# A change to a kernel

A Trainium2 kernel in raw Bass. Each change is traced through the code before it is run; then its result is given, and at the end why.

## The inputs

From the reference program:

~~~python
kernel_name = 'mk_audio_tower_d2_tok_audfeat1024_r4_a8d014'
~~~

The reference program's inputs, by name, type and shape:

~~~text
x: float32 [64, 32, 125]
L0_tok_W: float32 [256, 512]
L0_attn_W_qkv: float32 [256, 4096]
L0_attn_W_out: float32 [2048, 256]
L0_ffn_router_w: float32 [256, 8]
L0_ffn_w1: float32 [8, 256, 704]
L0_ffn_v1: float32 [8, 256, 704]
L0_ffn_w2: float32 [8, 704, 256]
L0_ffn_bias: float32 [256]
L1_attn_w_attn: float32 [256, 768]
L1_attn_b_attn: float32 [768]
L1_attn_la_attn: float32 [256, 16]
L1_attn_lb_attn: float32 [16, 768]
L1_attn_w_proj: float32 [256, 256]
L1_attn_b_proj: float32 [256]
L1_attn_la_proj: float32 [256, 16]
L1_attn_lb_proj: float32 [16, 256]
L1_attn_kv_scale: float32 []
L1_attn_kv_zero_point: float32 []
L1_ffn_W1: float32 [1024, 256]
L1_ffn_b1: float32 [1024]
L1_ffn_W2: float32 [256, 1024]
L1_ffn_b2: float32 [256]
~~~

## The kernel

This version passes the check below. Parts that the changes do not touch are left out, as marked.

~~~python
from contextlib import ExitStack
import concourse.bass as bass
from concourse import mybir
F32 = mybir.dt.float32
BF16 = mybir.dt.bfloat16
I32 = mybir.dt.int32
U32 = mybir.dt.uint32
ALU = mybir.AluOpType
ACT = mybir.ActivationFunctionType
AX = mybir.AxisListType
RMAX = bass.bass_isa.ReduceOp.max
P = 128
B, S, D = 64, 15, 256
T = B * S
NC = 2
TC = T // NC
GRP = 4 * S
NG = T // GRP
GC = NG // NC
GP = 64
NT = T // 120
DK = D // P
KT_TOK = 512 // P
NPAIR = 8
HD0 = 64
NE, F = 8, 704
WE_COLS = DK * 2 * F + 6 * D
W2_AT = DK * 2 * F
EPS = 1e-5
MAGIC = 1.5 * 2.0 ** 23
TOPK = 2
NH1, HD1 = 16, 16
NU = NT // 2
LORA, LORA_SCALE = 16, 2.0
H1 = 1024
HM = H1 // P
HALF = P // 2
NHALF = (TOPK * T) // HALF + NE
# ... lines 39 to 45 stand in the diff
    ctx = ExitStack()
    with ctx:
        def sb(name, shape, dt=F32):
            return ctx.enter_context(nc.sbuf_tensor(name, shape, dt))
        def sem(name):
            return ctx.enter_context(nc.semaphore(name))
        ps = ctx.enter_context(nc.psum_tensor("ps", [P, 8, 512], F32))
        h = sb("h", [P, DK, T])
        hn_flat = sb("hn", [P, DK * NG * GP])
        hn = hn_flat[:, :].rearrange("p (k g t) -> p k g t", k=DK, g=NG)
        hn_dense = hn_flat[:, 0:DK * T].rearrange("p (k t) -> p k t", k=DK)
        ident = sb("ident", [P, P])
        mean_w = sb("mean_w", [P, P])
        eps = sb("eps", [P, 1])
        rstd = sb("rstd", [TT, NC, 4])
        probe = sb("probe", [1, 12])
        experts = sb("experts", [P, NE, WE_COLS])
        arena = sb("arena", [P, 12352])
        def cut(n0, n):
            return arena[:, n0:n0 + n]
        QT_AT, KT_AT, PT_AT, V_AT, OT_AT, S_AT = 0, 2048, 2880, 3840, 5888, 7808
        MASK_AT, WQKV_AT, WOUT_AT = 9856, 10816, 11840
        xp = cut(0, 3840).rearrange("p (c k t) -> p c k t", c=NC, k=KT_TOK)
        w_tok = cut(S_AT, 1024).rearrange("p (k d) -> p k d", k=KT_TOK)
        pe_sb = sb("pe_sb", [P, DK, S])
        ln_parts = cut(V_AT, 3840).rearrange("p (c w k t) -> p c w k t", c=NC, w=2, k=DK)
        ln_xc, ln_sq = ln_parts[:, :, 0, :, :], ln_parts[:, :, 1, :, :]
        qT = cut(QT_AT, 2048).rearrange("p (g h q) -> p g h q", g=NG, h=2)
        kT = cut(KT_AT, 480)
        pT = cut(PT_AT, 960).rearrange("p (g q) -> p g q", g=GC)
        vB = cut(V_AT, 1024).rearrange("p (g d) -> p g d", g=NG)
        oT = cut(OT_AT, 1920).rearrange("p (r t) -> p r t", r=2)
        sc = cut(S_AT, 2048).rearrange("p (c g r k) -> p c g r k", c=NC, g=GC, r=2)
        mask0 = cut(MASK_AT, 960).rearrange("p (n r k) -> p n r k", n=NPAIR, r=2)
        w_qkv = cut(WQKV_AT, 1024).rearrange("p (k n) -> p k n", k=DK)
        w_out = cut(WOUT_AT, 512).rearrange("p (r n) -> p r n", r=2)
        stat0 = sb("stat0", [P, NC, 3, GC * 2])
        hs = nc.dram_tensor("hs", (T, D), F32, kind="Internal").ap()
        ys = nc.dram_tensor("ys", (TOPK * T + NSLOT * P, D), F32, kind="Internal").ap()
        hn_rows = cut(0, 2048).rearrange("p (t d) -> p t d", t=NT)
        x_in_sb = cut(2048, 512).rearrange("p (b d) -> p b d", b=2)
        x_T = cut(2560, 512).rearrange("p (b k s) -> p b k s", b=2, k=DK)
        hid = cut(3072, 2 * F).rearrange("p (b f) -> p b f", b=2)
# ... lines 89 to 96 stand in the diff
            return arena[0:rows, 6528 + n0:6528 + n0 + n]
# ... lines 98 to 105 stand in the diff
        ends = small(424, 8)
        begins = small(432, 8)
        slot = small(440, 64).rearrange("p (t e) -> p t e", t=NT)
        picked = small(504, 256).rearrange("p (w n t e) -> p w n t e", w=2, n=TOPK, t=NT)
        slots_f = small(760, 16)
        ended = small(776, NHALF * NE).rearrange("p (s e) -> p s e", e=NE)
        expert_f = small(1080, NHALF)
# ... lines 113 to 137 stand in the diff
        lora_att_a, lora_att_b = arena[0:LORA, 512:768], arena[0:LORA, 768:1536]
        lora_proj_a, lora_proj_b = arena[0:LORA, 1536:1792], arena[0:LORA, 1792:2048]
        small1 = cut(12160, 80)
        b_qk, b_proj, b_up, b_down = small1[:, 0:4], small1[:, 4:6], small1[:, 6:14], small1[:, 14:16]
        kv_scale, kv_zero, parity, mask1 = small1[:, 16:17], small1[:, 17:18], small1[:, 18:20], small1[:, 20:80]
        wide = experts[:, :, :].rearrange("p e n -> p (e n)")
        def lay(n0, n):
            return wide[:, n0:n0 + n]
        q1 = lay(4096, 2048).rearrange("p (f g t) -> p f g t", f=DK, g=NG)
        k1 = lay(6144, 3840).rearrange("p (r f t) -> p r f t", r=2, f=DK)
        kq = lay(9984, 1920).rearrange("p (c f t) -> p c f t", c=NC, f=DK)
        v1 = lay(11904, 2048).rearrange("p (t n) -> p t n", t=NT)
        v1B = lay(13952, 4096).rearrange("p (g n d) -> p g n d", g=NG, n=NH1 // 2)
        sc1_parts = [lay(18048, 4096), cut(6528, 4096)]
        sc1 = [part.rearrange("p (b j a r k) -> p b j a r k", b=2, j=4, a=4, r=2) for part in sc1_parts]
        sc1_rows = [part.rearrange("p (b n k) -> p b n k", b=2, k=GP) for part in sc1_parts]
        pT1 = lay(22144, 4096).rearrange("p (b a n q) -> p b a n q", b=2, a=2, n=NH1 // 2)
# ... lines 155 to 159 left out
        stat1 = cut(3840, 384).rearrange("p (u s n) -> p u s n", u=NU, s=3)
# ... lines 161 to 170 left out
        pe_in, ident_in, mask0_in = sem("pe_in"), sem("ident_in"), sem("mask0_in")
        wqkv_in, wout_in, expert_in = sem("wqkv_in"), sem("wout_in"), sem("expert_in")
        out_done = sem("out_done")
        ones_set, hn_zeroed, blocks_zeroed = sem("ones_set"), sem("hn_zeroed"), sem("blocks_zeroed")
        q_zeroed = sem("q_zeroed")
        tok_done, h_added = sem("tok_done"), sem("h_added")
        ln_mean, ln_xc_set, ln_sq_set = sem("ln_mean"), sem("ln_xc_set"), sem("ln_sq_set")
        ln_var, ln_sd_set, ln_rs_set, hn_set = sem("ln_var"), sem("ln_sd_set"), sem("ln_rs_set"), sem("hn_set")
        ln_spread = sem("ln_spread")
        qk_done, qk_copied, v_done = sem("qk_done"), sem("qk_copied"), sem("v_done")
        v_copied = [sem("v_copied0"), sem("v_copied1")]
        s_done, s_masked, s_max, s_less = sem("s_done"), sem("s_masked"), sem("s_max"), sem("s_less")
        exp_done, sum_done, rec_done, prob_set = sem("exp_done"), sem("sum_done"), sem("rec_done"), sem("prob_set")
        t_done, pt_copied, pv_done, ot_copied = sem("t_done"), sem("pt_copied"), sem("pv_done"), sem("ot_copied")
        wo_done = sem("wo_done")
        pv_begun, scores_begun = sem("pv_begun"), sem("scores_begun")
        route_in, route_const_in, rows_stored = sem("route_in"), sem("route_const_in"), sem("rows_stored")
# ... lines 188 to 193 stand in the diff
        x_turned, x_copied = sem("x_turned"), sem("x_copied")
        up_done, gelu_done, hid_set = sem("up_done"), sem("gelu_done"), sem("hid_set")
        hid_turned, hidT_a, hidT_b = sem("hid_turned"), sem("hidT_a"), sem("hidT_b")
        down_done, y_copied = sem("down_done"), sem("y_copied")
        up_staged, down_staged = sem("up_staged"), sem("down_staged")
        got = [sem(f"got{c}") for c in range(NC)]
        att1_in, small1_in, bv_in, ffn1_in = sem("att1_in"), sem("small1_in"), sem("bv_in"), sem("ffn1_in")
        lora_done, lora_added, lay_zeroed = sem("lora_done"), sem("lora_added"), sem("lay_zeroed")
        late_zeroed = sem("late_zeroed")
        proj1_done, qk1_copied, k1_step, k1_set = (
            sem("proj1_done"), sem("qk1_copied"), sem("k1_step"), sem("k1_set"))
        v1_done, v1_biased, v1_step, v1_copied = sem("v1_done"), sem("v1_biased"), sem("v1_step"), sem("v1_copied")
        inv_set = sem("inv_set")
        s1_done, s1_masked, s1_max, s1_less = sem("s1_done"), sem("s1_masked"), sem("s1_max"), sem("s1_less")
        s1_less_pool, prob1_last = sem("s1_less_pool"), sem("prob1_last")
        exp1_done, sum1_done, rec1_done, prob1_set = sem("exp1_done"), sem("sum1_done"), sem("rec1_done"), sem("prob1_set")
        t1_done, pt1_copied, pv1_done, ot1_copied = sem("t1_done"), sem("pt1_copied"), sem("pv1_done"), sem("ot1_copied")
# ... lines 211 to 238 left out
        def keep_warm(pe, n, b=7):
            for _ in range(n):
                pe.matmul(bank(b, P), mean_w[:, :], mean_w[:, :], start=True, stop=True)
# ... lines 242 to 249 left out
        def ln_dve_center(dve, l, c, wait_h):
            wait_h(dve, c)
            dve.wait_ge(ln_mean, 2 * l + c + 1)
            dve.tensor_tensor(ln_xc[:, c, :, :], h[:, :, c * TC:(c + 1) * TC],
                              bank(4 + c).unsqueeze(1).broadcast_to([P, DK, TC]), ALU.subtract).then_inc(ln_xc_set, 1)
# ... lines 255 to 257 left out
        def ln_dve_scale(dve, l, c):
# ... lines 259 to 261 left out
            for k in range(DK):
                norm_out = (hn_dense[:, k, c * TC:(c + 1) * TC].rearrange("p (g t) -> p g t", g=GC) if l % 2
                            else hn[:, k, c * GC:(c + 1) * GC, 0:GRP])
                i = dve.tensor_tensor(norm_out,
                                      ln_xc[:, c, k, :].rearrange("p (g t) -> p g t", g=GC),
                                      bank(6 + c).rearrange("p (g t) -> p g t", g=GC), ALU.mult)
# ... lines 268 to 290 left out
        def _(sp):
# ... lines 292 to 319 left out
            sp.dma_start(route_const, a["route_const"]).then_inc(route_const_in, 16)
            sp.dma_start(dump_row, a["dump_row"]).then_inc(route_const_in, 16)
# ... lines 322 to 330 left out
            sp.dma_start(cut(0, 512), a["w_proj"]).then_inc(att1_in, 16)
            sp.dma_start(arena[0:LORA, 512:2048], a["lora"]).then_inc(att1_in, 16)
            sp.dma_start(small1, a["small1"]).then_inc(small1_in, 16)
            for b in range(2):
                sp.wait_ge(y_stored[b], 16 * ((NSLOT + 1 - b) // 2))
            for c in range(NC):
                for n in range(TOPK):
                    r0 = n * T + c * TC
                    sp.dma_start(y_got[0:TT, n, 4 * c:4 * c + 4, :],
                                 ys[r0:r0 + TC, :].rearrange("(t p) d -> p t d", p=TT)).then_inc(got[c], 16)
            sp.wait_ge(down_done, NSLOT)
# ... lines 342 to 350 left out
        def _(pe):
            pe.wait_ge(ones_set, 3)
            keep_warm(pe, 12)
# ... lines 354 to 366 left out
            keep_warm(pe, 4, 0)
            for c in range(NC):
                ln_pe_var(pe, 0, c)
                keep_warm(pe, 4, 0)
# ... lines 371 to 482 left out
                for t in range(4 * c, 4 * c + 4):
                    for k in range(DK):
                        mm = pe.matmul(ps[0:TT, 4, t * NE:(t + 1) * NE], hn_dense[:, k, t * TT:(t + 1) * TT],
                                       router[:, k, :], start=(k == 0), stop=(k == DK - 1))
                mm.then_inc(logits_done, 1)
            def turn_normed(c):
                pe.wait_ge(hn_set, 2 + c + 1)
                for t in range(4 * c, 4 * c + 4):
                    for k in range(DK):
                        mm = pe.transpose(ps[0:TT, t // 2, (t % 2) * D + k * P:(t % 2) * D + (k + 1) * P],
                                          hn_dense[:, k, t * TT:(t + 1) * TT], ident[:, :])
                    if t % 2:
                        mm.then_inc(rows_turned, 1)
            ln_pe_var(pe, 1, 1)
            turn_normed(0)
            ln_pe_spread(pe, 1, 1)
            pe.wait_ge(route_in, 32)
# ... lines 500 to 505 stand in the diff
                      start=True, stop=False, skip_group_check=True)
            for t in range(NT):
# ... lines 508 to 524 stand in the diff
                    mm = pe.transpose(ps[:, 7, k * P:(k + 1) * P], x_in_sb[:, b, k * P:(k + 1) * P], ident[:, :])
                mm.then_inc(x_turned, 1)
            def up(t, b, e, banks, both=True):
                if both:
                    pe.wait_ge(up_staged, 2 * t + banks[0] // 2 + 1)
                for j in banks:
                    for k in range(DK):
                        mm = pe.matmul(ps[0:HALF, j, 0:FH], x_T[:, b, k, 0:HALF],
                                       experts[:, e, k * 2 * F + j * FH:k * 2 * F + (j + 1) * FH],
                                       start=(k == 0), stop=(k == DK - 1))
                        if both:
                            mm = pe.matmul(ps[HALF:P, j, 0:FH], x_T[:, b, k, HALF:P], up_b[:, k, j * FH:(j + 1) * FH],
                                           start=(k == 0), stop=(k == DK - 1))
                    mm.then_inc(up_done, 1)
            def expert_at(t):
                return pe.value_load(expert_of[0:1, bass.ds(2 * t, 1)], min_val=0, max_val=NE - 1)
            def turn_hidden(t, b, first=False):
                pe.wait_ge(hid_set, 2 * t + 2)
# ... lines 543 to 587 left out
            with pe.Fori(1, NSLOT // 2) as u:
                expert_tile(u, 0)
                expert_tile(u, 1)
            expert_tile(NSLOT // 2, 0, at=3)
            turn_hidden(NSLOT - 1, 0)
            down(NSLOT - 1, 0, both=False)
# ... lines 594 to 600 left out
            keep_warm(pe, 16)
            pe.wait_ge(lora_added, 1)
            for t in range(NT):
                if t == 4:
                    keep_warm(pe, 8)
# ... lines 606 to 612 left out
            keep_warm(pe, 4, 0)
            for c in range(NC):
                ln_pe_var(pe, 2, c)
                keep_warm(pe, 4, 0)
# ... lines 617 to 686 left out
            keep_warm(pe, 12)
            scores1(2)
            keep_warm(pe, 14)
            scores1(3)
            for u in range(NU):
                if u == 2:
                    pe.wait_ge(s1_masked, NU)
                    keep_warm(pe, 16, 0)
# ... lines 695 to 706 left out
            keep_warm(pe, 4, 0)
            for c in range(NC):
                ln_pe_var(pe, 3, c)
                keep_warm(pe, 4, 0)
# ... lines 711 to 713 left out
            keep_warm(pe, 4, 0)
            pe.wait_ge(x_all, 1)
            keep_warm(pe, 13, 0)
# ... lines 717 to 727 left out
            for n in range(2, 5):
                pe.wait_ge(hid_range, 2 * n)
                keep_warm(pe, 16, 0)
            pe.wait_ge(hid_range, 10)
            keep_warm(pe, 2, 0)
            pe.wait_ge(hid_all, 1)
            keep_warm(pe, 13, 0)
# ... lines 735 to 744 left out
        def _(act):
# ... lines 746 to 820 left out
            act.wait_ge(route_step, LOGITS_LESS)
            act.activation(prob, prob, ACT.Exp).then_inc(route_exp, 1)
# ... lines 823 to 849 left out
            with act.Fori(1, NSLOT // 2) as u:
                expert_tile(2 * u, 0)
                expert_tile(2 * u + 1, 1)
            expert_tile(NSLOT - 1, 0, at=3)
            copy_hidden(NSLOT - 1, 0)
# ... lines 855 to 946 left out
        def _(dve):
# ... lines 948 to 951 left out
            for c in range(NC):
                for m in range(DK):
                    dve.wait_ge(tok_done, 2 * c + m + 1)
                    dve.tensor_tensor(h[:, m, c * TC:(c + 1) * TC].rearrange("p (b s) -> p b s", s=S),
                                      bank(2 * c + m).rearrange("p (b s) -> p b s", s=S),
                                      pe_sb[:, m, :].unsqueeze(1).broadcast_to([P, TC // S, S]),
                                      ALU.add).then_inc(h_added, 1)
# ... lines 959 to 967 left out
            def mask_and_max(i, c, first):
# ... lines 969 to 974 left out
                for r in range(2):
                    dve.wait_ge(s_done, 2 * n + r + 1)
                    dve.tensor_tensor(
                        sc[:, c, :, r, 0:GRP], bank(2 + r).rearrange("p (g k) -> p g k", g=GC),
                        mask0[:, i, r, :].unsqueeze(1).broadcast_to([P, GC, GRP]), ALU.add).then_inc(s_masked, 1)
                dve.wait_ge(s_masked, 2 * n + 2)
                dve.tensor_reduce(stat0[:, c, 0, :], rows(c), AX.X, ALU.max).then_inc(s_max, 1)
                dve.wait_ge(s_max, n + 1)
                dve.tensor_tensor(rows(c), rows(c), stat(c, 0), ALU.subtract).then_inc(s_less, 1)
            def sums(i, c):
                n = 2 * i + c
                dve.wait_ge(exp_done, n + 1)
                dve.tensor_reduce(stat0[:, c, 1, :], rows(c), AX.X, ALU.add).then_inc(sum_done, 1)
# ... lines 988 to 999 left out
            def add_out(i, c, last=False):
                n = 2 * i + c
                for m in range(DK):
                    dve.wait_ge(wo_done, 2 * n + m + 1)
                    part = h[:, m, c * TC:(c + 1) * TC]
                    dve.tensor_tensor(part, bank(2 * c + m if last else 4 + m), part, ALU.add).then_inc(h_added, 1)
# ... lines 1006 to 1028 left out
            ln_dve_invert(dve, 1, 1)
            ln_dve_scale(dve, 1, 1)
            steps = 0
            def step(ins):
                nonlocal steps
                steps += 1
                ins.then_inc(route_step, 1)
                dve.wait_ge(route_step, steps)
            def over(x, axis, shape):
                return x.unsqueeze(axis).broadcast_to(shape)
            dve.wait_ge(logits_done, NC)
            logits = ps[0:TT, 4, 0:NT * NE].rearrange("p (t e) -> p t e", t=NT)
            dve.wait_ge(route_const_in, 32)
            step(dve.tensor_reduce(top, logits, AX.X, ALU.max))
            step(dve.tensor_tensor(prob, logits, over(top, 2, [TT, NT, NE]), ALU.subtract))
            assert steps == LOGITS_LESS
            dve.wait_ge(route_exp, 1)
# ... lines 1046 to 1062 stand in the diff
            step(dve.tensor_scalar(n_tiles, n_tiles, MAGIC, MAGIC, ALU.add, ALU.subtract))
            step(dve.tensor_tensor(ends_by, over(n_tiles, 1, [TT, NE, NE]), upto, ALU.mult))
            step(dve.tensor_reduce(ends, ends_by, AX.X, ALU.add))
            step(dve.tensor_tensor(begins, ends, n_tiles, ALU.subtract))
            step(dve.scalar_tensor_tensor(slot, over(begins, 1, [TT, NT, NE]), float(HALF),
                                          ps[0:TT, 5, 0:NT * NE].rearrange("p (t e) -> p t e", t=NT),
                                          ALU.mult, ALU.add))
            step(dve.tensor_tensor(picked[:, 0], pick, over(slot, 1, [TT, TOPK, NT, NE]), ALU.mult))
            step(dve.tensor_reduce(slots_f, picked[:, 0], AX.X, ALU.add))
# ... lines 1072 to 1100 stand in the diff
                for m in range(DK):
                    part = h[:, m, c * TC:(c + 1) * TC]
                    dve.scalar_tensor_tensor(part, bank(2 * c + m), moe_bias[:, m:m + 1], part,
                                             ALU.add, ALU.add).then_inc(h_moe, 1)
            def gate_values(t, b):
                for j in range(2):
                    dve.wait_ge(gelu_done, 2 * t + j + 1)
                    dve.wait_ge(up_done, 4 * t + j + 3)
                    part = hid[:, b, j * FH:(j + 1) * FH]
                    dve.tensor_tensor(part, bank(2 + j, FH), part, ALU.mult).then_inc(hid_set, 1)
            def copy_turned(t, b):
                dve.wait_ge(hid_turned, 2 * t + 2)
                dve.tensor_copy(hid_T[:, b, 4, :], ps[:, 5, 0:P])
                dve.tensor_copy(hid_T[0:F - 5 * P, b, 5, :], ps[0:F - 5 * P, 5, P:2 * P]).then_inc(hidT_b, 1)
            def copy_y(u, b, first=False):
                dve.wait_ge(down_done, 2 * u + b + 1)
                if not first:
                    dve.wait_ge(y_stored[b], 16 * u)
                dve.tensor_scalar(y_sb[:, b, :], bank(6, D), slot_gate[:, bass.ds(2 * u + b, 1)], None, ALU.mult)\
# ... lines 1120 to 1126 left out
            def second_expert(t):
                return dve.value_load(expert_of[0:1, bass.ds(2 * t + 1, 1)], min_val=0, max_val=NE - 1)
            def expert_tile(u, b, at=2):
                t = 2 * u + b
                if at > 0:
                    copy_turned(t - 1, 1 - b)
                if at != 3:
                    e = second_expert(t + 1)
                    stage_up(t + 1, 0, e)
                gate_values(t, b)
                if at != 3:
                    stage_up(t + 1, 1, e)
                if at > 0:
                    copy_y(u + b - 1, 1 - b, at == 1)
            dve.wait_ge(experts_set, 1)
            dve.wait_ge(rows_out_set, 1)
            dve.wait_ge(expert_in, 16 * NE)
# ... lines 1144 to 1150 stand in the diff
            expert_tile(1, 1)
            with dve.Fori(2, NSLOT // 2) as u:
                expert_tile(u, 0)
                expert_tile(u, 1)
            expert_tile(NSLOT // 2, 0, at=3)
            copy_turned(NSLOT - 1, 0)
            copy_y(NSLOT // 2, 0)
            dve.wait_ge(lora_done, 1)
            for k in range(DK):
                for n in range(2):
                    part = w_att[:, k, n * 384:(n + 1) * 384]
                    dve.scalar_tensor_tensor(part, ps[:, 2 * k + n, 0:384], LORA_SCALE, part, ALU.mult, ALU.add)
                i = dve.scalar_tensor_tensor(w_proj[:, k, :], bank(4 + k, D), LORA_SCALE, w_proj[:, k, :],
                                             ALU.mult, ALU.add)
            i.then_inc(lora_added, 1)
            dve.wait_ge(small1_in, 16)
            dve.wait_ge(down_done, NSLOT)
            dve.memset(hn[:, :, :, GRP:GP], 0.0)
            dve.reciprocal(inv_scale, kv_scale).then_inc(inv_set, 1)
            dve.tensor_scalar(b_q, b_qk[:, 0:2], HD1 ** -0.5, None, ALU.mult).then_inc(inv_set, 1)
            for t in range(NT):
                dve.wait_ge(got[t // 4], 16 * TOPK)
                row = y_got[0:TT, 0, t, :]
                dve.tensor_tensor(row, row, y_got[0:TT, 1, t, :], ALU.add).then_inc(y_mixed, 1)
# ... lines 1175 to 1182 left out
            for w, wide_w in enumerate((w_up, w_down)):
                dve.tensor_reduce(q_stat[:, w:w + 1], wide_w, AX.X, ALU.max, apply_absolute_value=True).then_inc(w_max, 1)
            def to_levels(x, steps, n):
                for s1, s2, op0, op1 in ((inv_scale, kv_zero, ALU.mult, ALU.add), (0.0, 255.0, ALU.max, ALU.min),
                                         (MAGIC, MAGIC, ALU.add, ALU.subtract),
                                         (kv_zero, kv_scale, ALU.subtract, ALU.mult)):
                    dve.tensor_scalar(x, x, s1, s2, op0, op1).then_inc(steps, 1)
                    n += 1
                    dve.wait_ge(steps, n)
            def bias_values1(c):
                for n in range(2):
                    dve.wait_ge(v1_done, 2 * c + n + 1)
                    dve.tensor_tensor(v1[:, 4 * c + 2 * n:4 * c + 2 * n + 2, :],
                                      ps[:, 4 + 2 * n, :].rearrange("p (t n) -> p t n", t=2),
                                      b_v.unsqueeze(1).broadcast_to([P, 2, D]), ALU.add).then_inc(v1_biased, 1)
# ... lines 1198 to 1207 left out
            def mask_and_max1(u):
# ... lines 1209 to 1213 left out
                for j in range(4):
                    i = dve.tensor_tensor(
                        sc1_rows[u // 2][:, u % 2, 8 * j:8 * j + 8, 0:GRP],
                        bank(j).rearrange("p (n k) -> p n k", n=8),
                        mask1.unsqueeze(1).broadcast_to([P, 8, GRP]), ALU.add)
                i.then_inc(s1_masked, 1)
                dve.wait_ge(s1_masked, u + 1)
                dve.tensor_reduce(stat1[:, u, 0, :], rows1(u), AX.X, ALU.max).then_inc(s1_max, 1)
                if u not in (1, 2):
                    dve.wait_ge(s1_max, u + 1)
                    dve.tensor_tensor(rows1(u), rows1(u), stats1(u, 0), ALU.subtract).then_inc(s1_less, 1)
            def sums1(u):
                dve.wait_ge(exp1_done, u + 1)
                dve.tensor_reduce(stat1[:, u, 1, :], rows1(u), AX.X, ALU.add).then_inc(sum1_done, 1)
# ... lines 1228 to 1246 left out
            dve.tensor_tensor(rows1(NU - 1), rows1(NU - 1), stats1(NU - 1, 2), ALU.mult).then_inc(prob1_last, 1)
            dve.wait_ge(w_all, 1)
            dve.tensor_scalar(q_stat[:, 4:6], q_stat[:, 2:4], 1.0 / 127.0, 1e-8, ALU.mult, ALU.max).then_inc(w_step, 1)
# ... lines 1250 to 1252 left out
            for w, wide_w in enumerate((w_up, w_down)):
                dve.tensor_scalar(wide_w, wide_w, q_stat[:, 6 + w:7 + w], MAGIC, ALU.mult, ALU.add).then_inc(w_step, 1)
# ... lines 1255 to 1257 left out
            for c in range(NC):
                for m in range(DK):
                    dve.wait_ge(out1_done, 2 * c + m + 1)
                    part = h[:, m, c * TC:(c + 1) * TC]
                    dve.scalar_tensor_tensor(part, bank(2 * c + m), b_proj[:, m:m + 1], part, ALU.add, ALU.add)\
# ... lines 1263 to 1265 left out
            for c in range(NC):
                ln_dve_invert(dve, 3, c)
                dve.wait_ge(ln_spread, 6 + c + 1)
                for k in range(DK):
                    n = 2 * c + k
                    dve.tensor_tensor_reduce(hn_dense[:, k, c * TC:(c + 1) * TC], ln_xc[:, c, k, :], bank(6 + c),
                                             1.0, -3e38, ALU.mult, ALU.max,
                                             accum_out=q_stat[:, 12 + n:13 + n]).then_inc(hn_set, 1)
                for k in range(DK):
                    n = 2 * c + k
                    dve.wait_ge(hn_set, 6 + n + 1)
                    dve.tensor_reduce(q_stat[:, 16 + n:17 + n], hn_dense[:, k, c * TC:(c + 1) * TC], AX.X, ALU.min,
                                      negate=True).then_inc(x_range, 1)
            def levels(at, all_reduced, step_sem, inv_sem, factor, w):
# ... lines 1280 to 1288 left out
                then(dve.tensor_scalar(col(2), col(0), col(1), 255e-8, ALU.add, ALU.max))
                then(dve.reciprocal(col(3), col(2)))
                dve.tensor_scalar(col(4), col(3), 255.0, None, ALU.mult).then_inc(inv_sem, 1)
                dve.wait_ge(inv_sem, 1)
                then(dve.tensor_scalar(col(5), col(1), col(4), MAGIC, ALU.mult, ALU.add))
                then(dve.tensor_scalar(col(5), col(5), MAGIC, MAGIC + 255.0, ALU.max, ALU.min))
                then(dve.tensor_scalar(col(6), col(5), -1.0, MAGIC, ALU.mult, ALU.add))
                then(dve.tensor_scalar(col(7), col(6), 255.0, None, ALU.add))
                then(dve.tensor_scalar(col(8), col(2), 1.0 / 255.0, None, ALU.mult))
                then(dve.tensor_tensor(factor, col(8), q_stat[:, 4 + w:5 + w], ALU.mult))
                assert n == LEVEL_STEPS
            dve.wait_ge(x_range, 4)
            dve.tensor_reduce(q_stat[:, 8:10], q_stat[:, 12:20].rearrange("p (w n) -> p w n", w=2), AX.X, ALU.max)\
                .then_inc(x_range, 1)
            levels(24, x_all, x_step, x_inv, q_stat[:, 20:21], 0)
            for c in range(NC):
                part = x_q[:, :, c * TC:(c + 1) * TC]
                dve.wait_ge(x_rounded, c + 1)
                dve.tensor_scalar(part, x_m[:, :, c * TC:(c + 1) * TC], MAGIC, q_stat[:, 30:31],
                                  ALU.subtract, ALU.max).then_inc(x_clipped, 1)
                dve.wait_ge(x_clipped, c + 1)
                dve.tensor_scalar(part, part, q_stat[:, 31:32], None, ALU.min).then_inc(x_q_set, 1)
            for n in range(5):
                m0, m1 = RANGE_ROWS[n], RANGE_ROWS[n + 1]
                dve.wait_ge(hid1_set, m1)
                dve.tensor_reduce(q_stat[:, 32 + n:33 + n], hid1[:, m0:m1, :], AX.XY, ALU.max).then_inc(hid_range, 1)
                dve.tensor_reduce(q_stat[:, 37 + n:38 + n], hid1[:, m0:m1, :], AX.XY, ALU.min, negate=True)\
                    .then_inc(hid_range, 1)
            dve.wait_ge(hid_range, 10)
            dve.tensor_reduce(q_stat[:, 10:12], q_stat[:, 32:42].rearrange("p (w m) -> p w m", w=2), AX.X, ALU.max)\
                .then_inc(hid_range, 1)
            levels(48, hid_all, hid_step, hid_inv, q_stat[:, 21:22], 1)
            def clip_low(n):
                c, m = n // 4, n % 4 * 2
                dve.wait_ge(hid_rounded, n + 1)
                dve.tensor_scalar(hid_q[:, m:m + 2, c * TC:(c + 1) * TC], hid1[:, m:m + 2, c * TC:(c + 1) * TC],
                                  MAGIC, q_stat[:, 54:55], ALU.subtract, ALU.max).then_inc(hid_clipped, 1)
# ... lines 1326 to 1336 left out
            for m in range(DK):
                dve.wait_ge(down1_done, DK + m + 1)
                dve.scalar_tensor_tensor(out_sb[:, m, TC:T], bank(2 + m), q_stat[:, 21:22], h[:, m, TC:T],
                                         ALU.mult, ALU.add).then_inc(final[1], 1)
        @block.gpsimd
        def _(pool):
            pool.memset(ones[:, :], 1.0).then_inc(ones_set, 1)
            pool.wait_ge(tok_done, DK * NC)
            pool.memset(qT[:, :, :, GRP:GP], 0.0).then_inc(q_zeroed, 1)
            pool.wait_ge(hn_set, 2)
            pool.memset(sc[:, :, :, :, GRP:GP], 0.0).then_inc(blocks_zeroed, 1)
            def normalise(i, c):
                n = 2 * i + c
                pool.wait_ge(rec_done, n + 1)
                part = sc[:, c, :, :, 0:GRP].rearrange("p g r k -> p (g r) k")
                pool.tensor_tensor(part, part, stat0[:, c, 2, :].unsqueeze(2).broadcast_to([P, 2 * GC, GRP]),
                                   ALU.mult).then_inc(prob_set, 1)
            with pool.Fori(0, NPAIR) as i:
                normalise(i, 0)
                normalise(i, 1)
            def load_rows(t):
                pool.indirect_dma_start(
                    out=x_in_sb[:, t % 2, :], out_offset=None, in_=hs,
                    in_offset=bass.IndirectOffsetOnAxis(ap=row_in[:, t:t + 1], axis=0)).then_inc(x_loaded[t % 2], 16)
            def store_rows(t):
                pool.wait_ge(y_copied, t + 1)
# ... lines 1363 to 1368 stand in the diff
            load_rows(1)
            pool.wait_ge(rows_out_set, 1)
            for t in range(2, NSLOT):
                pool.wait_ge(x_turned, t - 1)
                load_rows(t)
                if t > 2:
                    store_rows(t - 3)
            store_rows(NSLOT - 3)
            store_rows(NSLOT - 2)
            store_rows(NSLOT - 1)
            pool.wait_ge(down_done, NSLOT)
            pool.memset(q1[:, :, :, GRP:GP], 0.0).then_inc(lay_zeroed, 1)
            pool.memset(v1B, 0.0).then_inc(lay_zeroed, 1)
            pool.memset(sc1_rows[0][:, :, :, GRP:GP], 0.0).then_inc(lay_zeroed, 1)
            pool.wait_ge(w_max, 2)
            pool.partition_all_reduce(q_stat[:, 2:4], q_stat[:, 0:2], P, RMAX).then_inc(w_all, 1)
            pool.wait_ge(hn_set, 6)
            pool.memset(sc1_rows[1][:, :, :, GRP:GP], 0.0).then_inc(late_zeroed, 1)
            def normalise1(u):
                pool.wait_ge(rec1_done, u + 1)
                part = sc1_rows[u // 2][:, u % 2, :, 0:GRP]
                pool.tensor_tensor(part, part, stat1[:, u, 2, :].unsqueeze(2).broadcast_to([P, 2 * NH1, GRP]),
                                   ALU.mult).then_inc(prob1_set, 1)
            def subtract_max1(u):
                pool.wait_ge(s1_max, u + 1)
                part = sc1_rows[u // 2][:, u % 2, :, 0:GRP]
                pool.tensor_tensor(part, part, stat1[:, u, 0, :].unsqueeze(2).broadcast_to([P, 2 * NH1, GRP]),
                                   ALU.subtract).then_inc(s1_less_pool, 1)
# ... lines 1397 to 1401 left out
            for c in range(NC):
                pool.wait_ge(ln_xc_set, 2 * 3 + c + 1)
                for m in range(DK):
                    part = h[:, m, c * TC:(c + 1) * TC]
                    pool.tensor_scalar(part, part, b_down[:, m:m + 1], None, ALU.add).then_inc(h_biased, 1)
# ... lines 1407 to 1410 left out
            for m in range(DK):
                pool.wait_ge(out_scaled, m + 1)
                part = out_sb[:, m, 0:TC]
                pool.tensor_tensor(part, part, h[:, m, 0:TC], ALU.add).then_inc(final[0], 1)
def position_table():
    import numpy as np
    pos = np.arange(S, dtype=np.float32)[:, None]
    div = np.exp(np.arange(0, D, 2, dtype=np.float32) * np.float32(-(np.log(10000.0) / D)))
    pe = np.zeros((S, D), dtype=np.float32)
    pe[:, 0::2] = np.sin(pos * div)
    pe[:, 1::2] = np.cos(pos * div)
# ... lines 1422 to 1434 left out
def layer1_masks():
# ... lines 1436 to 1441 left out
    return np.concatenate([np.stack([1 - odd, odd], axis=1).astype(np.float32), m.reshape(P, GRP)], axis=1)
def kernel(**inputs):
# ... lines 1444 to 1448 left out
    xp = np.concatenate([x, np.repeat(x[..., -1:], 8, axis=-1)], axis=-1)
    idx = np.arange(S)[:, None] * 8 + np.arange(16)[None, :]
    feats = xp[:, :, idx].transpose(3, 1, 0, 2).reshape(KT_TOK, P, NC, TC)
    arrays = {
        "x_patches": feats.transpose(1, 2, 0, 3),
        "w_tok": v["L0_tok_W"].T.reshape(KT_TOK, P, D).transpose(1, 0, 2),
        "pos_enc": position_table().T.reshape(DK, P, S).transpose(1, 0, 2),
        "identity": np.eye(P, dtype=np.float32),
        "mask0": layer0_mask(),
    }
    w = v["L0_attn_W_qkv"].reshape(DK, P, 4096)
    q = w[:, :, 0:2048].reshape(DK, P, NPAIR, 2, 2, HD0).transpose(2, 1, 0, 4, 3, 5).reshape(NPAIR, P, DK, 256)
    k_ = w[:, :, 2048:3072].reshape(DK, P, NPAIR, P).transpose(2, 1, 0, 3)
    v_ = w[:, :, 3072:4096].reshape(DK, P, NPAIR, P).transpose(2, 1, 0, 3)
    arrays["w_qkv"] = np.concatenate([q, k_, v_], axis=3)
    arrays["w_out"] = v["L0_attn_W_out"].reshape(NPAIR, 2, 2, HD0, D).transpose(0, 2, 3, 1, 4).reshape(NPAIR, P, 2, D)
    w1 = v["L0_ffn_w1"].reshape(NE, DK, P, F).transpose(0, 2, 1, 3)
    v1 = v["L0_ffn_v1"].reshape(NE, DK, P, F).transpose(0, 2, 1, 3)
    w2 = np.zeros((NE, 6 * P, D), np.float32)
    w2[:, 0:F] = v["L0_ffn_w2"]
    w2 = w2.reshape(NE, 6, P, D).transpose(0, 2, 1, 3)
# ... lines 1470 to 1476 stand in the diff
        (1 + TT * np.arange(TOPK * NT)[None, :] + r120[:, None]).astype(np.float32),
        np.tile(np.arange(P, dtype=np.float32), (TT, 1))], axis=1)
    arrays["dump_row"] = (1 + TOPK * T + P * np.arange(NSLOT)[None, :] + np.arange(P)[:, None]).astype(np.float32)
    arrays["w_att"] = v["L1_attn_w_attn"].reshape(DK, P, 3 * D).transpose(1, 0, 2)
    arrays["w_proj"] = v["L1_attn_w_proj"].reshape(DK, P, D).transpose(1, 0, 2).reshape(P, DK * D)
    arrays["lora"] = np.concatenate([v["L1_attn_la_attn"].T, v["L1_attn_lb_attn"], v["L1_attn_la_proj"].T,
                                     v["L1_attn_lb_proj"]], axis=1)
    arrays["small1"] = np.concatenate([
        v["L1_attn_b_attn"][0:2 * D].reshape(4, P).T, v["L1_attn_b_proj"].reshape(DK, P).T,
        v["L1_ffn_b1"].reshape(HM, P).T, v["L1_ffn_b2"].reshape(DK, P).T,
        np.broadcast_to(v["L1_attn_kv_scale"].reshape(1, 1), (P, 1)),
        np.broadcast_to(v["L1_attn_kv_zero_point"].reshape(1, 1), (P, 1)), layer1_masks()], axis=1)
    arrays["b_v"] = np.broadcast_to(v["L1_attn_b_attn"][2 * D:], (P, D))
    arrays["w_up"] = v["L1_ffn_W1"].T.reshape(DK, P, H1).transpose(1, 0, 2).reshape(P, DK * H1)
    arrays["w_down"] = v["L1_ffn_W2"].T.reshape(HM, P, D).transpose(1, 0, 2).reshape(P, HM * D)
    arrays["experts"] = np.concatenate([np.concatenate([w1, v1], axis=3).reshape(NE, P, DK * 2 * F),
                                        w2.reshape(NE, P, 6 * D)], axis=2)
# ... lines 1494 to 1499 left out
    out = nc.dram_tensor("out_dram", (P, DK, T), F32, kind="ExternalOutput").ap()
# ... lines 1501 to 1504 left out
~~~

## The check

Each version is built for the chip and then run in the instruction-level simulator with its race detector on. The run must end, and the outputs must be finite and agree with the reference within bounds. A version can fail by a data race, a semaphore race, a deadlock, NaN or inf, wrong values, a read of memory that it has not written, or a refusal by the build. The simulator fills memory that was never written with NaN and refuses most reads of bytes that still belong to an earlier tile.

## Change 1, to the kernel above

~~~diff
--- before.py
+++ after.py
@@ -39,7 +39,7 @@
 NSLOT = NHALF // 2
 FH = F // 2
 TT = 120
-LOGITS_LESS, CHOSEN = 2, 12
+LOGITS_LESS, CHOSEN = 2, 18
 LEVEL_STEPS = 8
 RANGE_ROWS = (0, 1, 3, 5, 7, 8)
 def build(nc, a, out):
@@ -89,8 +89,6 @@
         hid_T = cut(4480, 1536).rearrange("p (b f s) -> p b f s", b=2, f=6)
         y_sb = cut(6016, 512).rearrange("p (b d) -> p b d", b=2)
         y_got = cut(6528, 4096).rearrange("p (n t d) -> p n t d", n=TOPK, t=NT)
-        cmp_a = cut(10624, 512).rearrange("p (t e j) -> p t e j", t=NT, e=NE)
-        cmp_b = cut(11136, 512).rearrange("p (t e j) -> p t e j", t=NT, e=NE)
         up_b = cut(6528, DK * 2 * F).rearrange("p (k n) -> p k n", k=DK)
         down_b = hn_flat[:, 0:6 * D]
         def small(n0, n, rows=TT):
@@ -98,8 +96,9 @@
         top = small(0, 8)
         prob = small(8, 64).rearrange("p (t e) -> p t e", t=NT)
         norm = small(72, 16).rearrange("p (n t) -> p n t", n=2)
-        rank = small(88, 64).rearrange("p (t e) -> p t e", t=NT)
-        chosen = small(152, 72).rearrange("p (t e) -> p t e", e=NE)
+        order = small(88, 64).rearrange("p (t e) -> p t e", t=NT)
+        chosen = small(152, 36).bitcast(BF16).rearrange("p (t e) -> p t e", e=NE)
+        first = small(188, 8)
         pick = small(224, 128).rearrange("p (n t e) -> p n t e", n=TOPK, t=NT)
         n_tiles = small(352, 8)
         ends_by = small(360, 64).rearrange("p (e j) -> p e j", e=NE)
@@ -113,25 +112,32 @@
         slot_tile = small(1120, 16)
         slot_row = small(1136, 16)
         gates = small(1152, 16)
-        slot_work = cut(6528 + 1168, 2 * NSLOT).rearrange("p (n s) -> p n s", n=2)
-        row_hot = cut(2560, TOPK * NT * P).rearrange("p (i r) -> p i r", i=TOPK * NT)
-        tile_hot = cut(4608, TOPK * NT * 2 * NSLOT).rearrange("p (i w s) -> p i w s", i=TOPK * NT, w=2)
+        slot_work = cut(6528 + 1168, NSLOT).rearrange("p (n s) -> p n s", n=1)
+        row_work = cut(5760, 2 * NSLOT).rearrange("p (n s) -> p n s", n=2)
+        left = small(1206, 64).rearrange("p (t e) -> p t e", t=NT)
+        row_hot = cut(3072, TOPK * NT * P // 2).bitcast(BF16).rearrange("p (i r) -> p i r", i=TOPK * NT)
+        tile_hot = cut(4608, TOPK * NT * 5 * NSLOT // 2).bitcast(BF16).rearrange("p (i w s) -> p i w s", i=TOPK * NT, w=5)
+        tile_is = cut(5376, TOPK * NT * NSLOT // 2).bitcast(BF16).rearrange("p (i s) -> p i s", i=TOPK * NT)
+        gate_parts = cut(5632, 24).bitcast(BF16).rearrange("p (w i) -> p w i", w=3)[0:TT]
+        gate_left = cut(5664, 16)[0:TT]
+        before_b = cut(10880, TT // 2).bitcast(BF16)[0:TT]
         row_in = sb("row_in", [P, NSLOT], U32)
         row_out = sb("row_out", [P, NSLOT], U32)
         slot_gate = sb("slot_gate", [P, NSLOT])
         expert_of = sb("expert_of", [1, NHALF], I32)
         router = sb("router", [P, DK, NE])
-        ROUTE_COLS = TT + 2 * NE * NE + NHALF + TOPK * NT + P
+        ROUTE_COLS = TT + NE + NE * NE + NHALF + TOPK * NT + P
         route_const = cut(7808, ROUTE_COLS)[0:TT]
         dump_row = cut(7808 + ROUTE_COLS, NSLOT)
         before = route_const[:, 0:TT]
-        lower = route_const[:, TT:TT + 64].rearrange("p (e j) -> p e j", e=NE)
-        upto = route_const[:, TT + 64:TT + 128].rearrange("p (e j) -> p e j", e=NE)
-        half_no = route_const[:, TT + 128:TT + 128 + NHALF]
+        first_no = route_const[:, TT:TT + NE]
+        upto = route_const[:, TT + NE:TT + NE + 64].rearrange("p (e j) -> p e j", e=NE)
+        half_no = route_const[:, TT + NE + 64:TT + NE + 64 + NHALF]
         tile_no = half_no[:, 0:NSLOT]
-        choice_no = route_const[:, TT + 128 + NHALF:TT + 128 + NHALF + 16]
-        row_no = route_const[:, TT + 128 + NHALF + 16:ROUTE_COLS]
-        ones = sb("ones", [TT, TT])
+        choice_no = half_no[:, 0:TOPK * NT]
+        token_no = route_const[:, TT + NE + 64 + NHALF:TT + NE + 64 + NHALF + 1]
+        row_no = route_const[:, TT + NE + 64 + NHALF + 16:ROUTE_COLS]
+        ones = sb("ones", [TT, TT], BF16)
         moe_bias = sb("moe_bias", [P, DK])
         w_att = cut(10624, 1536).rearrange("p (k n) -> p k n", k=DK)
         w_proj = cut(0, 512).rearrange("p (k n) -> p k n", k=DK)
@@ -188,6 +194,8 @@
         logits_done, rows_turned, rows_copied = sem("logits_done"), sem("rows_turned"), sem("rows_copied")
         route_step, route_exp, count_done = sem("route_step"), sem("route_exp"), sem("count_done")
         places_set, hot_set = sem("places_set"), sem("hot_set")
+        before_set, gate_hot_set, gates_turned, gates_set = (
+            sem("before_set"), sem("gate_hot_set"), sem("gates_turned"), sem("gates_set"))
         turned_to_slots, rows_in_set, rows_out_set, experts_set = (
             sem("turned_to_slots"), sem("rows_in_set"), sem("rows_out_set"), sem("experts_set"))
         x_loaded, y_stored = ([sem(f"{name}{b}") for b in range(2)] for name in ("x_loaded", "y_stored"))
@@ -500,6 +508,7 @@
             route_logits(0)
             route_logits(1)
             turn_normed(1)
+            pe.wait_ge(before_set, 1)
             pe.wait_ge(route_step, CHOSEN)
             pos = ps[0:TT, 5, 0:(NT + 1) * NE].rearrange("p (t e) -> p t e", e=NE)
             pe.matmul(pos, ones[:, :], chosen[:, NT, :].unsqueeze(1).broadcast_to([TT, NT + 1, NE]),
@@ -508,17 +517,22 @@
                 pe.matmul(pos[:, t + 1:NT + 1, :], ones[:, :],
                           chosen[:, t, :].unsqueeze(1).broadcast_to([TT, NT - t, NE]),
                           start=False, stop=False, skip_group_check=True)
-            mm = pe.matmul(pos, before, chosen, start=False, stop=True, skip_group_check=True)
+            mm = pe.matmul(pos, before_b, chosen, start=False, stop=True, skip_group_check=True)
             mm.then_inc(count_done, 1)
-            keep_warm(pe, 15)
-            for i in range(TOPK * NT):
-                if i % NT == 0:
-                    pe.wait_ge(hot_set, i // NT + 1)
-                mm = pe.matmul(ps[:, 6, 0:2 * NSLOT], row_hot[0:TT, i, :],
-                               tile_hot[0:TT, i, :, :].rearrange("p w s -> p (w s)"),
-                               start=(i == 0), stop=(i == TOPK * NT - 1))
-            mm.then_inc(turned_to_slots, 1)
-            keep_warm(pe, 18)
+            keep_warm(pe, 14)
+            def to_slots(columns, out):
+                for i in range(TOPK * NT):
+                    if i % NT == 0:
+                        pe.wait_ge(hot_set, i // NT + 1)
+                    mm = pe.matmul(out, row_hot[0:TT, i, :],
+                                   tile_hot[0:TT, i, columns, :].rearrange("p w s -> p (w s)"),
+                                   start=(i == 0), stop=(i == TOPK * NT - 1))
+                return mm
+            to_slots(slice(0, 2), ps[:, 6, 0:2 * NSLOT]).then_inc(turned_to_slots, 1)
+            keep_warm(pe, 8)
+            pe.wait_ge(gate_hot_set, 1)
+            to_slots(slice(2, 5), ps[:, 5, 0:3 * NSLOT]).then_inc(gates_turned, 1)
+            keep_warm(pe, 10)
             def turn_rows(u, b):
                 pe.wait_ge(x_loaded[b], 16 * u + 16)
                 for k in range(DK):
@@ -1046,17 +1060,22 @@
             step(dve.tensor_reduce(norm[:, 0, :], prob, AX.X, ALU.add))
             step(dve.reciprocal(norm[:, 1, :], norm[:, 0, :]))
             step(dve.tensor_tensor(prob, prob, over(norm[:, 1, :], 2, [TT, NT, NE]), ALU.mult))
-            cube = [TT, NT, NE, NE]
-            step(dve.tensor_tensor(cmp_a[0:TT], over(prob, 2, cube), over(prob, 3, cube), ALU.is_equal))
-            step(dve.tensor_tensor(cmp_a[0:TT], cmp_a[0:TT], over(lower, 1, cube), ALU.mult))
-            step(dve.tensor_tensor(cmp_b[0:TT], over(prob, 2, cube), over(prob, 3, cube), ALU.is_gt))
-            step(dve.tensor_tensor(cmp_a[0:TT], cmp_a[0:TT], cmp_b[0:TT], ALU.add))
-            step(dve.tensor_reduce(rank, cmp_a[0:TT], AX.X, ALU.add))
             step(dve.memset(chosen[:, NT, :], 0.0))
-            step(dve.tensor_scalar(chosen[:, 0:NT, :], rank, float(TOPK), None, ALU.is_lt))
+            flat = [TT, NT, NE]
+            for n in range(TOPK):
+                rest = left if n else prob
+                step(dve.tensor_reduce(top, rest, AX.X, ALU.max))
+                step(dve.tensor_tensor(order, rest, over(top, 2, flat), ALU.is_equal))
+                step(dve.tensor_tensor(order, order, over(first_no, 1, flat), ALU.mult))
+                step(dve.tensor_reduce(first, order, AX.X, ALU.max))
+                step(dve.tensor_tensor(pick[:, n, :, :], order, over(first, 2, flat), ALU.is_equal))
+                if n == 0:
+                    step(dve.scalar_tensor_tensor(left, pick[:, 0, :, :], -2.0, prob, ALU.mult, ALU.add))
+            dve.tensor_tensor(chosen[:, 0:NT, :], pick[:, 0, :, :], pick[:, 1, :, :], ALU.add).then_inc(route_step, 1)
+            steps += 1
             assert steps == CHOSEN
-            for n in range(TOPK):
-                step(dve.tensor_scalar(pick[:, n, :, :], rank, float(n), None, ALU.is_equal))
+            step(dve.tensor_tensor(picked[:, 1], pick, over(prob, 1, [TT, TOPK, NT, NE]), ALU.mult))
+            step(dve.tensor_reduce(gates, picked[:, 1], AX.X, ALU.add))
             dve.wait_ge(count_done, 1)
             counts = ps[0:TT, 5, NT * NE:(NT + 1) * NE]
             step(dve.tensor_scalar(n_tiles, counts, HALF / 2 - 0.5, 1.0 / HALF, ALU.add, ALU.mult))
@@ -1072,29 +1091,33 @@
             step(dve.tensor_scalar(slot_tile, slots_f, (P - 1) / 2, 1.0 / P, ALU.subtract, ALU.mult))
             step(dve.tensor_scalar(slot_tile, slot_tile, MAGIC, MAGIC, ALU.add, ALU.subtract))
             dve.scalar_tensor_tensor(slot_row, slot_tile, -float(P), slots_f, ALU.mult, ALU.add).then_inc(places_set, 1)
-            step(dve.tensor_tensor(picked[:, 1], pick, over(prob, 1, [TT, TOPK, NT, NE]), ALU.mult))
-            step(dve.tensor_reduce(gates, picked[:, 1], AX.X, ALU.add))
             hot = [TT, TOPK * NT, NSLOT]
-            step(dve.tensor_tensor(tile_hot[0:TT, :, 0, :], over(slot_tile, 2, hot), over(tile_no, 1, hot), ALU.is_equal))
-            step(dve.tensor_tensor(tile_hot[0:TT, :, 1, :], tile_hot[0:TT, :, 0, :], over(gates, 2, hot), ALU.mult))
-            step(dve.tensor_tensor(tile_hot[0:TT, :, 0, :], tile_hot[0:TT, :, 0, :], over(choice_no, 2, hot), ALU.mult))
+            step(dve.tensor_tensor(tile_is[0:TT], over(slot_tile, 2, hot), over(tile_no, 1, hot), ALU.is_equal))
+            step(dve.tensor_tensor(tile_hot[0:TT, :, 0, :], tile_is[0:TT], over(choice_no, 2, hot), ALU.mult))
+            step(dve.tensor_scalar(tile_hot[0:TT, :, 1, :], tile_is[0:TT], token_no, None, ALU.mult))
             dve.wait_ge(places_set, 1)
             for n in range(TOPK):
                 dve.tensor_tensor(row_hot[0:TT, n * NT:(n + 1) * NT, :], over(slot_row[:, n * NT:(n + 1) * NT], 2, [TT, NT, P]),
                                   over(row_no, 1, [TT, NT, P]), ALU.is_equal).then_inc(hot_set, 1)
+            step(dve.tensor_copy(gate_parts[:, 0, :], gates))
+            step(dve.tensor_tensor(gate_left, gates, gate_parts[:, 0, :], ALU.subtract))
+            step(dve.tensor_copy(gate_parts[:, 1, :], gate_left))
+            step(dve.tensor_tensor(gate_parts[:, 2, :], gate_left, gate_parts[:, 1, :], ALU.subtract))
+            dve.wait_ge(turned_to_slots, 1)
+            number, work, empty = slot_work[:, 0, :], row_work[:, 0, :], row_work[:, 1, :]
+            step(dve.tensor_scalar(number, ps[:, 6, 0:NSLOT], float(TT), None, ALU.mult))
+            step(dve.tensor_tensor(number, ps[:, 6, NSLOT:2 * NSLOT], number, ALU.add))
+            step(dve.tensor_scalar(work, number, T + 0.5, -float(T), ALU.is_gt, ALU.mult))
+            step(dve.scalar_tensor_tensor(work, number, -1.0, work, ALU.add, ALU.add))
+            dve.tensor_scalar(row_in[:, :], work, 0.0, None, ALU.max).then_inc(rows_in_set, 1)
             step(dve.tensor_tensor(ended, over(ends, 1, [TT, NHALF, NE]), over(half_no, 2, [TT, NHALF, NE]), ALU.is_le))
             step(dve.tensor_reduce(expert_f, ended, AX.X, ALU.add))
             dve.tensor_scalar(expert_of[:, :], expert_f[0:1, :], NE - 1.0, None, ALU.min).then_inc(experts_set, 1)
-            dve.wait_ge(turned_to_slots, 1)
-            number = ps[:, 6, 0:NSLOT]
-            work = slot_work[:, 0, :]
-            step(dve.tensor_scalar(work, number, T + 0.5, -float(T), ALU.is_gt, ALU.mult))
-            step(dve.scalar_tensor_tensor(work, number, -1.0, work, ALU.add, ALU.add))
-            dve.tensor_scalar(row_in[:, :], work, 0.0, None, ALU.max).then_inc(rows_in_set, 1)
-            empty = slot_work[:, 1, :]
+            for w in range(3):
+                i = dve.tensor_tensor(tile_hot[0:TT, :, 2 + w, :], tile_is[0:TT], over(gate_parts[:, w, :], 2, hot), ALU.mult)
+            i.then_inc(gate_hot_set, 1)
             step(dve.tensor_scalar(empty, number, 0.0, None, ALU.is_equal))
             step(dve.tensor_tensor(empty, empty, dump_row, ALU.mult))
-            dve.tensor_copy(slot_gate[:, :], ps[:, 6, NSLOT:2 * NSLOT])
             dve.scalar_tensor_tensor(row_out[:, :], number, -1.0, empty, ALU.add, ALU.add).then_inc(rows_out_set, 1)
             def add_moe(c):
                 dve.wait_ge(y_turned, 4 * c + 4)
@@ -1144,7 +1167,14 @@
             e = second_expert(0)
             for part in range(2):
                 stage_up(0, part, e, first=True)
+            dve.wait_ge(gates_turned, 1)
             dve.memset(hid_T[HALF:P, :, 5, :], 0.0)
+            dve.tensor_copy(slot_gate[:, :], ps[:, 5, 0:NSLOT]).then_inc(gates_set, 1)
+            for n in range(1, 3):
+                dve.wait_ge(gates_set, n)
+                dve.tensor_tensor(slot_gate[:, :], slot_gate[:, :], ps[:, 5, n * NSLOT:(n + 1) * NSLOT],
+                                  ALU.add).then_inc(gates_set, 1)
+            dve.wait_ge(gates_set, 3)
             expert_tile(0, 0, at=0)
             expert_tile(0, 1, at=1)
             expert_tile(1, 0, at=1)
@@ -1363,6 +1393,8 @@
                 pool.indirect_dma_start(
                     out=ys, out_offset=bass.IndirectOffsetOnAxis(ap=row_out[:, t:t + 1], axis=0),
                     in_=y_sb[:, t % 2, :], in_offset=None).then_inc(y_stored[t % 2], 16)
+            pool.wait_ge(route_const_in, 32)
+            pool.tensor_copy(before_b, before).then_inc(before_set, 1)
             pool.wait_ge(rows_stored, 16 * NC)
             pool.wait_ge(rows_in_set, 1)
             load_rows(0)
@@ -1470,7 +1502,7 @@
     arrays["router"] = v["L0_ffn_router_w"].reshape(DK, P, NE).transpose(1, 0, 2)
     arrays["moe_bias"] = v["L0_ffn_bias"].reshape(DK, P).T
     r8, r120 = np.arange(NE), np.arange(TT)
-    row = np.concatenate([(r8[None, :] < r8[:, None]).ravel(), (r8[None, :] <= r8[:, None]).ravel(),
+    row = np.concatenate([NE - r8, (r8[None, :] <= r8[:, None]).ravel(),
                           np.arange(NHALF)]).astype(np.float32)
     arrays["route_const"] = np.concatenate([
         (r120[:, None] < r120[None, :]).astype(np.float32), np.tile(row, (TT, 1)),
~~~

### Trace

1. The diff in order.
   - `CHOSEN` goes from 12 to 18.
   - `cmp_a` and `cmp_b` (10624..11648) go. `rank` becomes `order`, `chosen` becomes bf16, and `first` is new.
   - The work buffers are re-laid: `slot_work`, `row_work`, `left`, `row_hot`, `tile_hot` (5 columns), `tile_is`, `gate_parts`, `gate_left`, `before_b`. `ones` becomes bf16.
   - `route_const` drops `lower`, and adds `first_no` and `token_no`.
   - Semaphores `before_set`, `gate_hot_set`, `gates_turned` and `gates_set` are new.
   - PE: waits on `before_set`, and runs slot matmuls twice, in bank 6 and then bank 5.
   - DVE: new top-2 choice, gate split, row numbers, expert index moved, and gate sums before the first expert tile.
   - Pool: writes `before_b`. Host: new constant columns.

2. Constants: T=960, NT=8, NHALF=30+8=38, NSLOT=19. Does `assert steps == CHOSEN` hold? Two steps precede the exponential; the norm reduce, reciprocal and multiply give 5; the memset gives 6. Trip n=0 has five steps plus `left`, giving 12. Trip n=1 has five, giving 17. The unwaited `chosen` add and `steps += 1` give 18. The next `step` waits for 19, which matches its own increment. All increments come from DVE, so 18 cannot be reached without the chosen add.

3. Is the choice right under ties? `order` is 1 at maxima, times `first_no` = 8-e, giving 8..1. Its maximum is the smallest tied e. `pick` compares with that positive value, so non-maxima at 0 never match. `left` subtracts 2 at the first pick, below any probability, so the second trip finds the next one. The reduces write F32. `chosen` in bf16 holds 0 and 1 exactly.

4. Constant columns: 120 + 8 + 64 + 38 + 16 + 128 = 374 = `ROUTE_COLS`. The host row is `NE - r8`, `upto` and halves, then 16 choice columns, then 128 rows. `token_no` is the first of the 16: 1+r, in 1..120. `choice_no` is 0..15 from `half_no`. The slot number is 120*i + 1 + r, as before. Both factors are bf16-exact and each slot has at most one contributor. The first trip gives 1+r, i=7 gives 841+r, and i=15 gives 1801+r.

5. Layout in arena columns:
   - `chosen` 6680..6716, `first` 6716..6724, `pick` from 6752.
   - `slot_work` 7696..7715, `left` 7734..7798, then `route_const` 7808..8182 and `dump_row` to 8201.
   - `row_hot` 3072..4096, `tile_hot` 16*5*19/2=760, so 4608..5368. `tile_is` 5376..5528, `gate_parts` 5632..5656, `gate_left` 5664..5680, `row_work` 5760..5798.

   No two that live together overlap. `row_work` lies in `ln_xc` for c=1, which DVE last reads in `ln_dve_scale(dve, 1, 1)`, before the `route_step` waits that it passes ahead of writing `row_work`. `left` enters the old `oT`, whose PE readers precede the `wo_done` waits.

6. Does the expert phase overwrite these too early? `hid` (3072..4480) covers `row_hot`, but GELU follows up matmuls, which PE issues after both `to_slots` calls; the Trainium skill's TensorE page says matmuls complete in program order. `hid_T` (4480..6016) covers `tile_hot`; the memset of f=5 touches 5120..5248, and `dve.wait_ge(gates_turned, 1)` stands before it. The other `hid_T` writes follow `hid_set`, later on DVE. `up_b` staging by DVE waits for `rows_out_set`, after `number` and `dump_row` are read. That closes the reuse on the printed queues.

7. Bank 5: counts and places sit at columns 0..72. DVE reads both before places, hots and `gate_hot_set`. PE waits for that semaphore, then its i=0 `start` clears and writes 0..57. DVE reads only after `gates_turned`. Next, `turn_hidden` writes there after `hid_set`, which follows the `gates_set` wait for 3. In bank 6, DVE reads numbers after `turned_to_slots`, and PE is then in banks 7 and 5. No same-bank meeting is left.

8. Is `tile_hot` complete at each pass? Columns 0 and 1 finish under `step` before either `hot_set` increment, and `row_hot` halves give values 1 and 2. PE waits for 1 at i=0 and 2 at i=8. Columns 2..4 are written after DVE passes `turned_to_slots`; the third write carries `gate_hot_set`, and DVE is strict FIFO. Inputs `gate_parts` and `tile_is` were waited for. The final slice "p w s" is contiguous, 57 wide. Both operands are bf16, as are `ones`/`chosen` and `before_b`/`chosen`.

9. Gate values: three bf16 pieces of about 8 bits each keep nearly fp32. Every piece is multiplied by one-hot 0/1. The matmul accumulates in fp32. The adds take `gates_set` 1, 2, 3 with a wait between, and `copy_y` reads after the last. Each add has one PSUM input, which VectorE allows.

10. Can the new waits cycle? Pool passes `route_const_in` 32 (two DMAs of 16), copies SBUF to SBUF, and sets `before_set`. DVE waits for `turned_to_slots` after its `hot_set` increments; PE waits for `gate_hot_set`, which DVE issues without needing `gates_turned`. `rows_in_set` feeds Pool, and DVE does not need it. No cycle follows.

11. `before_b` is 10880..10940, written by Pool and read by PE in the last count matmul. Earlier it is `w_qkv`; `route_const` lands on `sc` at 7808, so its load must follow score readers, and the waits carrying that are left out. Later it is `w_att` (10624..12160), whose load and wait are also left out. If that load waits only for what guarded `cmp_a`, such as `route_step`, it could cross PE's read. No printed line shows this, so it stays open and is no finding.

12. Row output: `work` gives number-1, or number-1-960 above 960, clamped at 0 for empties. `empty` selects `dump_row`. With `number` now in SBUF across all 128 partitions the formulas match the old ones. `expert_of` keeps its inputs, and its `experts_set` still precedes DVE's wait.

13. Weighing: counts, values, banks and printed lifetimes all close. The riskiest new access is PE's read of `before_b`; `pe.wait_ge(before_set, 1)` closes its producer side, while the later reload is not visible. The `tile_hot` reuse is closed by the `gates_turned` wait. The forecast is that the version should pass, the doubt being a race at `before_b`.

Verdict before the run: it passes the check (chance of passing: 77 in 100).

### Result

The version passed the check. It also gave the right result on a Trainium2 chip.

## Why change 1 passed

A near version failed with a data race:

~~~text
RaceCondition: Single-core race (core 0)
WRITE(arena) without proper synchronization with prior op READ(arena) which is PE instruction #1518, but this WRITE is only synchronized with PE instructions through #1510.
Prior Instruction I-764 :  PE Matmult out=[dt.float32@ps_set+3075:[[4096, 120], [1, 1]]] in=[dt.float32@mean_w_set:[[128, 128], [1, 1]], dt.float32@arena_set+5640:[[12352, 128], [1, 120]]] start_tensor_calc=False stop_tensor_calc=True tile_size=(128, 128) tile_position=(0, 0)  update:S[ln_var]++1
[cut]
~~~

From that version to this one:

~~~diff
--- before.py
+++ after.py
@@ -121,5 +121,5 @@
         gate_parts = cut(5632, 24).bitcast(BF16).rearrange("p (w i) -> p w i", w=3)[0:TT]
         gate_left = cut(5664, 16)[0:TT]
-        before_b = cut(5696, TT // 2).bitcast(BF16)[0:TT]
+        before_b = cut(10880, TT // 2).bitcast(BF16)[0:TT]
         row_in = sb("row_in", [P, NSLOT], U32)
         row_out = sb("row_out", [P, NSLOT], U32)
~~~

The easiest place to break is where Pool puts `before_b`. Its only added wait is `pool.wait_ge(route_const_in, 32)`, and the message shows that in the near version Pool's waits did not cover the last layer norm reads on PE.

In the near version `before_b` was `cut(5696, TT // 2)`, columns 5696..5756. `ln_parts` starts at `V_AT` = 3840 with 960 columns per part, so `ln_sq` for c=0 is 4800..5760. The message names a PE read of arena from 5640, 120 columns wide (5640..5760), that increments `ln_var`. That is the last slice of this `ln_sq`. The message does not print the writer; it is likely `pool.tensor_copy(before_b, before)`, synchronized with PE only through #1510, while the read is #1518.

`cut(10880, TT // 2)` moves the bytes to 10880..10940, outside `ln_parts` (3840..7680). They lie in the old `w_qkv` (10816..11840), which layer 0's projections read. Pool has by then passed its `rec_done` waits for every pair in `normalise`; the load's own waits are left out. Towards PE, `pe.wait_ge(before_set, 1)` orders the copy before the matmul with `before_b`.

The deciding rule, that a write must be ordered after earlier readers of its bytes, comes from the message.

The trace in hindsight. The forecast was right. Step 11 came nearest: it picked `before_b`, but weighed only the later `w_att` load. It named `w_qkv` as the earlier owner without closing its readers, and no step compared `before_b` with the `ln_sq` reads that the near version hit. Step 6 is incomplete where it says "the memset of f=5 touches 5120..5248": the slice takes both b, so it also writes 5888..6016. The `gates_turned` wait and DVE order are unaffected by that. Step 5's ranges recount correctly, as does step 2's 18. Step 11 rested on left-out lines for the reload. The pass settles in the simulator that the reload races with no PE read of `before_b`; the chip run shows a right result there.

To carry over. When a change gives a new writer on another engine a scratch range in a shared arena, compare that range with the last readers of every earlier view over it, and check that the writer's own waits cover those readers.
